# A change to a kernel

A Trainium2 kernel in raw Bass. Each change is traced through the code before it is run; then its result is given, and at the end why.

## The inputs

From the reference program:

~~~python
kernel_name = 'mk_prb_d1_jaxref_r4_6372e9'
_drawn_inputs = setup_inputs
def setup_inputs(seed: int=0):
    np.random.seed(seed)
    _w = jnp.asarray
    def _L0_attn_setup():
        import jax, jax.numpy as jnp
        import numpy as np
        EMBED_DIM = 256
        NUM_HEADS = 16
        HEAD_DIM = EMBED_DIM // NUM_HEADS
        NUM_FEATS = 64
        YAT_EPS = 0.1
        BATCH = 4
        SEQ = 1024
        def _spherical_features(x, projection):
            x_norm = x / (jnp.linalg.norm(x, axis=-1, keepdims=True) + 1e-08)
            proj = jnp.einsum('bhsd,hfd->bhsf', x_norm, projection)
            return jax.nn.relu(proj) + YAT_EPS
        key = jax.random.key(seed)
        ks = jax.random.split(key, 6)
        s = 1.0 / np.sqrt(EMBED_DIM)
        return {'x': jax.random.normal(ks[0], (BATCH, SEQ, EMBED_DIM), jnp.float32), 'Wq': jax.random.normal(ks[1], (EMBED_DIM, EMBED_DIM), jnp.float32) * s, 'bq': jnp.zeros((EMBED_DIM,), jnp.float32), 'Wk': jax.random.normal(ks[2], (EMBED_DIM, EMBED_DIM), jnp.float32) * s, 'bk': jnp.zeros((EMBED_DIM,), jnp.float32), 'Wv': jax.random.normal(ks[3], (EMBED_DIM, EMBED_DIM), jnp.float32) * s, 'bv': jnp.zeros((EMBED_DIM,), jnp.float32), 'Wo': jax.random.normal(ks[4], (EMBED_DIM, EMBED_DIM), jnp.float32) * s, 'bo': jnp.zeros((EMBED_DIM,), jnp.float32), 'projection': jax.random.normal(ks[5], (NUM_HEADS, NUM_FEATS, HEAD_DIM), jnp.float32)}
    _L0_attn_in = _L0_attn_setup()
    def _L0_ffn_setup():
        import jax, jax.numpy as jnp
        import numpy as np
        NUM_EXPERTS = 8
        TOP_K = 2
        CAP_RATIO = 1.25
        INIT_STD = 0.02
        key = jax.random.key(seed)
        k1, k2, k3, k4 = jax.random.split(key, 4)
        B, T, H, F = (4, 512, 256, 1024)
        x = jax.random.normal(k1, (B, T, H), jnp.float32)
        router_w = jax.random.normal(k2, (NUM_EXPERTS, H), jnp.float32) * INIT_STD
        w1 = jax.random.normal(k3, (NUM_EXPERTS, H, F), jnp.float32) * INIT_STD
        w2 = jax.random.normal(k4, (NUM_EXPERTS, F, H), jnp.float32) * INIT_STD
        return {'x': x, 'router_w': router_w, 'w1': w1, 'w2': w2}
    _L0_ffn_in = _L0_ffn_setup()
    _d = {'L0_attn_x': _L0_attn_in['x'], 'L0_attn_Wq': _L0_attn_in['Wq'], 'L0_attn_bq': _L0_attn_in['bq'], 'L0_attn_Wk': _L0_attn_in['Wk'], 'L0_attn_bk': _L0_attn_in['bk'], 'L0_attn_Wv': _L0_attn_in['Wv'], 'L0_attn_bv': _L0_attn_in['bv'], 'L0_attn_Wo': _L0_attn_in['Wo'], 'L0_attn_bo': _L0_attn_in['bo'], 'L0_attn_projection': _L0_attn_in['projection'], 'L0_ffn_router_w': _L0_ffn_in['router_w'], 'L0_ffn_w1': _L0_ffn_in['w1'], 'L0_ffn_w2': _L0_ffn_in['w2']}
    _x0 = _d['L0_attn_x']
    _d['L0_attn_x'] = jax.random.normal(jax.random.fold_in(jax.random.key(seed), 1), (8, 1024, 256), dtype=_x0.dtype)
    del _x0
    return _d
def setup_inputs(seed=0):
    import zlib
    import numpy as np
    out = dict(_drawn_inputs(seed))
    spreads = {'L0_attn_bq': (0.0, 0.8),
     'L0_attn_bk': (0.0, 0.8),
     'L0_attn_bv': (0.0, 0.1),
     'L0_attn_bo': (0.0, 0.1)}
    factors = {'L0_attn_Wq': 5.889, 'L0_attn_Wk': 5.289, 'L0_attn_Wv': 2.89, 'L0_attn_projection': 8.0}
    for name, (base, spread) in spreads.items():
        noise = np.random.default_rng([zlib.crc32(name.encode()), seed]).standard_normal(out[name].shape)
        drawn = base * np.exp(spread * noise) if base else spread * noise
        out[name] = jnp.asarray(drawn.astype(out[name].dtype))
    for name, factor in factors.items():
        out[name] = (out[name] * factor).astype(out[name].dtype)
    return out
~~~

## The kernel

This version passes the check below. Parts that the changes do not touch are left out, as marked.

~~~python
from contextlib import ExitStack
import concourse.bass as bass
from concourse import mybir
P = 128
B, S, D = 8, 1024, 256
H, HD, F = 16, 16, 64
E, TOPK, FF = 8, 2, 1024
N = B * S
CAP = int(1.25 * N * TOPK / E) + 1
NT = S // P
HT = NT // 2
HS = HT * P
KC = D // P
PAIRS = H // 2
KVW = 2 * (HD + 1)
WCOLS = 3 * D + E
TS = 256
# ... lines 18 to 22 left out
GRP = 8
# ... lines 24 to 28 left out
W_SCALE = 16.0
R_SCALE = 256.0
# ... lines 31 to 34 left out
F32, F16, I32, U32 = mybir.dt.float32, mybir.dt.float16, mybir.dt.int32, mybir.dt.uint32
# ... lines 36 to 38 left out
PASSES = ((0, 0), (0, 1), (1, 0))
LANES = ((0, 1), (2, 3))
def prep(*names):
    return [("prep", n) for n in names]
# ... lines 43 to 50 stand in the diff
NTH = {use: n + 1 for part in (PREP, TAIL) for n, use in enumerate(part)}
# ... lines 52 to 58 stand in the diff
def reads(use, b):
    same = [u for u in (PREP if use[0] == "prep" else TAIL) if reader(u[1]) == reader(use[1])]
    return b * len(same) + same.index(use) + 1
SEQ = ([(u[0], u[1], 0) for u in PREP]
       + [(u[0], u[1], b + (u[0] == "prep")) for b in range(B - 1) for u in BODY]
# ... lines 64 to 68 left out
class Chain:
    def __init__(self, sem, per):
        self.sem, self.per = sem, per
    def start(self, eng, b):
        self.eng, self.base, self.n = eng, b * self.per, 0
    def step(self, ins):
        self.n += 1
        ins.then_inc(self.sem, 1)
    def wait(self):
        self.eng.wait_ge(self.sem, self.base + self.n)
    def link(self, ins):
        self.step(ins)
        self.wait()
    def end(self):
        assert self.n == self.per, (self.n, self.per)
def moe_attention(nc, x, Wq, bq, Wk, bk, Wv, bv, Wo, bo, proj_t, router_t, w1, w2, out):
# ... lines 85 to 87 left out
    meta = nc.dram_tensor("slot_table", [META_ROWS, 2], I32, kind="Internal").ap()
    wsplit = nc.dram_tensor("experts_split", [E, P, 4, 2, 1024], F16, kind="Internal").ap()
    with ExitStack() as ctx:
        def sb(name, shape, dt):
            return ctx.enter_context(nc.sbuf_tensor(name, shape, dt))
        def sem(name):
            return ctx.enter_context(nc.semaphore(name))
        bank = [ctx.enter_context(nc.psum_tensor(f"bank{i}", [P, 512], F32)) for i in range(8)]
        small = [bank[0], bank[1], bank[6]]
        big = bank[2:6]
        kvbank = bank[7]
        w_hl = sb("w_hl", [P, 2, KC, WCOLS], F16)
        wo_hl = sb("wo_hl", [P, 2, KC, D], F16)
        p_hl = sb("p_hl", [P, 2, KC, 512], F16)
        ident16 = sb("ident16", [P, P], F16)
        ident32 = sb("ident32", [P, P], F32)
        tri = sb("tri", [P, P], F16)
        ones16 = sb("ones16", [P, P], F16)
        cfeat = sb("cfeat", [P, P], F32)
        hsel = sb("hsel", [P, 32], F32)
        iota_e = sb("iota_e", [P, E], F32)
        iota_i = sb("iota_i", [P, 256], I32)
# ... lines 110 to 117 stand in the diff
        xg = sb("xg", [P, XR, 2, 2 * D], F16)
        AREA = 16384 + 166528 + 3072
        EXPERT = 4 * 2 * 1024
        area = sb("area", [P, AREA // 4], F32)
        cursor = [EXPERT // 2]
        def view(shape, dt):
            n = 1
            for k in shape:
                n *= k
            words = n * (2 if dt == F16 else 4) // 4
            a = area[:, cursor[0]:cursor[0] + words]
            cursor[0] += words
            assert cursor[0] * 4 <= AREA, cursor[0] * 4
            if dt != F32:
                a = a.bitcast(dt)
            names = "abcd"[:len(shape)]
            if len(shape) > 1:
                a = a.rearrange(f"p ({' '.join(names)}) -> p {' '.join(names)}", **dict(zip(names, shape)))
            return a
        x_in = [view([HT, D], F32) for _ in range(2)]
# ... lines 138 to 144 stand in the diff
        v32 = view([NT, D + E], F32)
        vp = view([NT, H, 32], F32)
        vsum = view([H, HD + 1], F32)
# ... lines 148 to 151 left out
        rq = view([PAIRS, 2, HS], F16)
        kvt = view([256], F32)
        cs_b = view([H, HD + 1], F32)
# ... lines 155 to 160 stand in the diff
        norm = view([2, HT, 4, 8], F32)
        rn = view([HT, 2, 8], F32)
        nd = view([HT, H, HD + 1], F32)
        dn = view([HT, H], F32)
        o_hl = view([HT, 2, D], F16)
        oT = view([HT, 2 * KC, P], F16)
        osb = [view([2, D], F32) for _ in range(2)]
        w_raw = [view([1024], F32) for _ in range(2)]
        w_st = [view([2, 1024], F16) for _ in range(2)]
        bn = view([NT, 6], F32)
        mv = view([NT, 2], F32)
        va = view([NT], F32)
        vy = view([NT], F32)
# ... lines 174 to 179 stand in the diff
        mx = view([NT, 8], F32)
        mi = view([NT, 8], U32)
        ix = view([2, NT], F32)
        oh = view([2, NT, E], F32)
        m16 = view([NT + 1, E], F16)
# ... lines 185 to 195 left out
        vtmp = view([4, D], F32)
        stage = rq.rearrange("p a b c -> p (a b c)").bitcast(F32)
# ... lines 198 to 205 stand in the diff
        dump_i = oh.bitcast(I32)[:, :, 0, :]
        we = area[:, 0:E * EXPERT // 2].bitcast(F16)
        cursor[0] = E * EXPERT // 2
        moe_xT = [view([2 * KC, TS], F16) for _ in range(XT)]
        h32 = [view([2, TS], F32) for _ in range(4)]
# ... lines 211 to 217 stand in the diff
        w_ready = sem("w_ready")
        zero_stored = sem("zero_stored")
        norm_guess = sem("norm_guess")
        pool_norm = sem("pool_norm")
        norm_ready = sem("norm_ready")
# ... lines 223 to 233 left out
        prep_filled, attn_filled = sem("prep_filled"), sem("attn_filled")
        prep_read, attn_read = sem("prep_read"), sem("attn_read")
        prep_taken, attn_taken = sem("prep_taken"), sem("attn_taken")
# ... lines 237 to 243 stand in the diff
        vsum_ready = sem("vsum_ready")
        feat_filled = sem("feat_filled")
# ... lines 246 to 262 left out
        dve_prep, dve_attn, dve_table = sem("dve_prep"), sem("dve_attn"), sem("dve_table")
# ... lines 264 to 274 left out
        def small_ap(phase, part, name, b, eng=None):
            i, before = small_use((part, name), b)
            if eng is not None and before is not None:
                use = before[0:2]
                eng.wait_ge(read[use[0], reader(use[1])], reads(use, before[2]))
            return small[i]
        def nth(part, name, b):
            return b * PER[part] + NTH[(part, name)]
        def wait_read(eng, part, name, b, wait=None):
            (wait or (lambda e, s_, v_: e.wait_ge(s_, v_)))(eng, read[part, reader(name)], reads((part, name), b))
# ... lines 285 to 319 left out
        def sp_turn(sp, b, phase, x_next=True):
# ... lines 321 to 350 left out
        def _(sp):
            for half in range(2):
                sp.dma_start(x_in[half], xrows[half * HS:(half + 1) * HS, :].rearrange("(t p) d -> p t d", p=P)) \
                    .then_inc(x_loaded[half], 16)
            for n, w in enumerate((Wq, Wk, Wv)):
# ... lines 356 to 362 stand in the diff
                             allow_slow_non_contiguous=True).then_inc(weights_loaded, 16)
            sp.wait_ge(proj_zeroed, 1)
            per_head = proj_t.rearrange("(m l) d f -> l d m f", m=KC)
            for l in range(H // KC):
                sp.dma_start(raw_p[l * HD:(l + 1) * HD, :, l * F:(l + 1) * F], per_head[l]).then_inc(proj_loaded, 16)
# ... lines 368 to 383 stand in the diff
            sp_turn(sp, B - 2, "body", x_next=False)
            for n in range(2):
                sp.wait_ge(w_out[n], 16 * 2 * (E - 1))
            for e in range(E):
                if e == 1:
# ... lines 389 to 391 left out
                    wait_read(sp, "attn", "out3", B - 1)
# ... lines 393 to 405 left out
        def w_high(act, e, c, first=False):
# ... lines 407 to 409 left out
            nc.scalar.activation(w_raw[c % 2], w_raw[c % 2], ACT.Copy, scale=R_SCALE).then_inc(w_scaled, 1)
            hold(act, w_scaled, e * 4 + c + 1)
# ... lines 412 to 429 stand in the diff
                act.wait_ge(feat_filled, b * FEAT_USES + n + 1)
                if j == 0 and g >= 2:
                    act.wait_ge(kv_tile_done, b * NT + 2 * (g - 1))
                nc.scalar.activation(rk[g % 2][:, :, :, j * P:(j + 1) * P],
                                     big[j][:, :].rearrange("p (t m f) -> p t m f", t=2, m=KC), ACT.Relu).then_inc(feat_relu, 1)
        def q_relu(act, b, half):
            for p_ in range(PAIRS):
                n = 2 * NT + half * PAIRS + p_
                act.wait_ge(feat_filled, b * FEAT_USES + n + 1)
                nc.scalar.activation(rq[:, p_, 0, :], big[n % BIG_BANKS][:, :], ACT.Relu).then_inc(feat_relu, 1)
        def take(act, phase, part, name, b):
            act.wait_ge(filled[part], nth(part, name, b))
            return small_ap(phase, part, name, b)
        def xn_high(act, b, half, first=False):
# ... lines 444 to 446 left out
            nc.scalar.copy(xhl[half][:, :, 0, :], xn).then_inc(xn_split, 1)
        def xT_copy(act, phase, b, half):
            for j in range(2):
                src = f16(take(act, phase, "prep", f"xT{2 * half + j}", b)).rearrange("p (t c q) -> p c t q", t=2, c=4)
                dst = xT[half].rearrange("p c (t q) -> p c t q", q=P)[:, :, 2 * j:2 * j + 2, :]
# ... lines 452 to 457 stand in the diff
                wait_read(act, "attn", f"out{2 * half + 1}", b - 1)
            for t in range(HT):
                n = half * HT + t
                ins = nc.scalar.activation(resid[:, n, :], x_in[half][:, t, :], ACT.Identity, bias=shift[:, n:n + 1],
# ... lines 462 to 470 stand in the diff
            nc.scalar.copy(o_hl.rearrange("p t l (h d) -> p l t h d", h=H)[:, 0], nd[:, :, :, 0:HD]).then_inc(o_high, 1)
        def oT_copy(act, phase, b, half):
            for j in range(2):
                src = f16(take(act, phase, "attn", f"oT{2 * half + j}", b)).rearrange("p (t c q) -> p t c q", t=2, c=4)
                nc.scalar.copy(oT[:, 2 * j:2 * j + 2], src).then_inc(attn_taken, 1)
        def act_turn(act, b, phase, first=False):
# ... lines 477 to 481 left out
            nc.scalar.activation(eg, dl, ACT.Exp, scale=1.0 / R_SCALE).then_inc(gate_exp, 1)
# ... lines 483 to 499 left out
            act.wait_ge(attn_filled, nth("attn", f"ab{HT - 1}", b))
# ... lines 501 to 508 left out
            if body:
# ... lines 510 to 515 stand in the diff
                v_copy(act, phase, b + 1, 3)
            if body:
# ... lines 518 to 525 left out
        def silu(act, t, u, first):
            for j in range(4):
# ... lines 528 to 530 left out
                nc.scalar.activation(h32[j].rearrange("p a b -> p (a b)"), big[j][:, :], ACT.Silu,
                                     scale=1.0 / R_SCALE).then_inc(mh_silu, 1)
        def y_scale(act, t, u, first):
# ... lines 534 to 537 left out
            for a in range(2):
                nc.scalar.activation(y_sb[u % 2][:, a, :], yb[:, a * D:(a + 1) * D], ACT.Copy,
                                     scale=mt[:, u % GRP, a, 1:2].bitcast(F32)).then_inc(my_read, 1)
        @block.scalar
        def _(act):
# ... lines 543 to 547 left out
            qk_read_half(act, 0, 0, 0, 2)
            xT_copy(act, "first", 0, 1)
# ... lines 550 to 555 stand in the diff
            v_copy(act, "first", 0, HT)
            v_copy(act, "first", 0, HT + 1)
# ... lines 558 to 562 left out
            wait_read(act, "attn", "out3", B - 1)
# ... lines 564 to 576 left out
        def qk_project(pe, b, half, first):
            for n in range(4):
# ... lines 579 to 585 stand in the diff
                    wait_read(pe, "prep", f"xT{2 * half + 1}", b)
                for i, (wl, xl) in enumerate(PASSES):
                    for k in range(KC):
                        c0 = side * D + m * P
                        mm = nc.tensor.matmul(big[n][:, :], w_hl[:, wl, k, c0:c0 + P], xT[half][:, xl * KC + k, :],
                                              start=(i == 0 and k == 0), stop=(i == 2 and k == KC - 1))
                mm.then_inc(qk_filled, 1)
        def x_transpose(pe, phase, b, half):
            pe.wait_ge(xl_split, b * 2 + half + 1)
            for j in range(2):
# ... lines 596 to 598 left out
                for tl in range(2):
                    for hl in range(2):
                        for k in range(KC):
                            mm = nc.tensor.transpose(dst[:, tl, hl * KC + k, :],
                                                     xhl[half][:, 2 * j + tl, hl, k * P:(k + 1) * P], ident16[:, :])
                mm.then_inc(prep_filled, 1)
        def v_project(pe, phase, b, t):
            half, tl = t // HT, t % HT
            dst = small_ap(phase, "prep", f"v{t}", b, pe)
            for i, (xl, wl) in enumerate(PASSES):
# ... lines 609 to 625 stand in the diff
                pe.wait_ge(qk_split, b * QK_USES + g // 2 * 4 + 4)
            for lanes in LANES:
# ... lines 628 to 634 stand in the diff
                    tok = ((2 * g + tl) % HT) * P
                    for m in range(KC):
                        c = (tl * KC + m) * P
                        for i, (kl, pl) in enumerate(PASSES):
                            for j in lanes:
                                rows_ = slice(32 * j, 32 * j + 32)
                                mm = nc.tensor.matmul(big[j][:, c:c + P], k_hl[g // 2][rows_, m, kl, tok:tok + P],
# ... lines 642 to 648 stand in the diff
            for m in range(KC):
                for s in range(2):
                    for j in range(4):
                        h = 8 * m + 2 * j + s
                        c = 2 * m + s
                        mm = nc.tensor.matmul(kvbank[32 * j:32 * j + 32, c * F:(c + 1) * F], vp[:, t, h, :],
                                              rk[t // 2 % 2][:, t % 2, m, (2 * j + s) * F:(2 * j + s + 1) * F],
                                              start=(t == 0 and c == 0), stop=(t == NT - 1), skip_group_check=True)
            mm.then_inc(kv_tile_done, 1)
        def q_features(pe, b, half, m):
            for lanes in LANES:
                for j in lanes:
                    n = 2 * NT + half * PAIRS + m * 4 + j
                    if half == 0 and m == 0:
                        pe.wait_ge(feat_relu, b * FEAT_USES + n - BIG_BANKS + 1)
                    else:
                        pe.wait_ge(qf_split, b * QF_USES + n - 2 * NT - BIG_BANKS + 1)
                for i, (pl, ql) in enumerate(PASSES):
                    for j in lanes:
# ... lines 668 to 670 left out
                        if i == 2:
                            mm.then_inc(feat_filled, 1)
        def attend(pe, phase, b, t):
# ... lines 674 to 678 left out
            for p_ in range(PAIRS):
                for i, (rl, kl) in enumerate(PASSES):
                    mm = nc.tensor.matmul(dst[:, p_ * KVW:(p_ + 1) * KVW], rq[:, p_, rl, tl * P:(tl + 1) * P],
                                          kv_hl[:, kl, p_, :], start=(i == 0), stop=(i == 2))
            mm.then_inc(attn_filled, 1)
        def o_transpose(pe, phase, b, half):
            for j in range(2):
# ... lines 686 to 688 left out
                for tl in range(2):
                    for hl in range(2):
                        for m in range(KC):
                            mm = nc.tensor.transpose(dst[:, tl, hl * KC + m, :],
                                                     o_hl[:, 2 * j + tl, hl, m * P:(m + 1) * P], ident16[:, :])
                mm.then_inc(attn_filled, 1)
        def o_project(pe, phase, b, half):
# ... lines 696 to 701 stand in the diff
                        for m in range(KC):
                            mm = nc.tensor.matmul(dst[:, tl * D:(tl + 1) * D], oT[:, 2 * j + tl, ol * KC + m, :],
                                                  wo_hl[:, wl, m, :], start=False,
                                              stop=(tl == 1 and i == 2 and m == KC - 1))
                mm.then_inc(attn_filled, 1)
        def count_ranks(pe, phase, b):
# ... lines 708 to 711 left out
            for s in range(1, NT + 1):
                mm = nc.tensor.matmul(dst[:, s * E:(NT + 1) * E], ones16[:, :], m16f[:, 0:(NT + 1 - s) * E],
                                      start=False, stop=(s == NT), skip_group_check=True)
            mm.then_inc(attn_filled, 1)
# ... lines 716 to 764 left out
        def v_and_squares(pe, phase, b, half, attended=None):
            v_project(pe, phase, b, half * HT)
            v_project(pe, phase, b, half * HT + 1)
            if attended is not None:
# ... lines 769 to 778 stand in the diff
            pe.wait_ge(rows_turned[t % XT], (t // XT + 1) * 32)
            for j in range(4):
                if not first:
                    pe.wait_ge(mh_silu, t * 4 + j - 3)
                for i2 in range(2):
                    c = 2 * j + i2
                    for i, (wl, xl) in enumerate(PASSES):
                        for k in range(KC):
                            mm = nc.tensor.matmul(
# ... lines 788 to 790 left out
                mm.then_inc(mh_filled, 1)
        def expert_out(pe, t, u, first):
# ... lines 793 to 797 left out
            for a in range(2):
                for c in range(FF // P):
                    for i, (hl, wl) in enumerate(PASSES):
                        off = (2 + c // 4) * 2048 + wl * 1024 + (c % 4) * D
                        mm = nc.tensor.matmul(yb[:, a * D:(a + 1) * D], hT[u % 2][:, c, hl, a * P:(a + 1) * P],
                                              we[:, bass.ds(e * EXPERT + off, D)],
                                              start=(c == 0 and i == 0), stop=(c == FF // P - 1 and i == 2))
            mm.then_inc(my_filled, 1)
        @block.tensor
        def _(pe):
            pe.wait_ge(pool_first, 20)
            x_transpose(pe, "first", 0, 0)
# ... lines 810 to 820 stand in the diff
            pe_turn(pe, B - 1, "tail")
            wait_read(pe, "attn", "out3", B - 1)
# ... lines 823 to 834 left out
        def w_low(pool, e, c):
            hold(pool, w_hi, e * 4 + c + 1)
            nc.gpsimd.tensor_tensor(w_st[c % 2][:, 1, :], w_raw[c % 2], w_st[c % 2][:, 0, :], ALU.subtract).then_inc(w_lo, 1)
        def x_low(pool, b, half):
            hold(pool, xn_split, b * 2 + half + 1)
            nc.gpsimd.tensor_tensor(xhl[half][:, :, 1, :], xn, xhl[half][:, :, 0, :], ALU.subtract).then_inc(xl_split, 1)
        def v_total(pool, b):
            wait_read(pool, "prep", "v7", b, hold)
            nc.gpsimd.tensor_tensor(vtmp, v32[:, 0:4, 0:D], v32[:, 4:8, 0:D], ALU.add).then_inc(pool_prep, 1)
            hold(pool, pool_prep, b * 2 + 1)
            nc.gpsimd.tensor_tensor(vtmp[:, 0:2, :], vtmp[:, 0:2, :], vtmp[:, 2:4, :], ALU.add).then_inc(pool_prep, 1)
            hold(pool, pool_prep, b * 2 + 2)
            nc.gpsimd.tensor_tensor(vsum[:, :, 0:HD], vtmp[:, 0, :].rearrange("p (h d) -> p h d", h=H),
                                    vtmp[:, 1, :].rearrange("p (h d) -> p h d", h=H), ALU.add).then_inc(vsum_ready, 1)
        def norm_refine(pool, b, half):
            g = nc.gpsimd
            steps = [(b * 2 + half) * 13]
            def link(ins, apart=False):
                ins.then_inc(pool_norm, 1)
                steps[0] += 1
                if apart:
                    hold(pool, pool_norm, steps[0])
                else:
                    pool.wait_ge(pool_norm, steps[0])
            hold(pool, norm_guess, b * 2 + half + 1)
            for _ in range(3):
                link(g.tensor_tensor(nu, nsq, ny, ALU.mult))
                link(g.tensor_tensor(nu, nu, ny, ALU.mult), apart=True)
# ... lines 863 to 869 stand in the diff
                k, t = n // NT, n % NT
                nc.gpsimd.indirect_dma_start(meta, bass.IndirectOffsetOnAxis(slot_i[:, k, t:t + 1], 0),
                                             rec[:, k, t, :], None).then_inc(meta_stored, 16)
        def pool_turn(pool, b, phase):
# ... lines 874 to 878 left out
            if not body:
                scatter(pool, b)
                w_low(pool, b, 2)
                w_low(pool, b, 3)
                return
# ... lines 884 to 896 stand in the diff
            ch = Chain(pool_first, 20)
            ch.start(pool, 0)
            ch.step(g.memset(clear, 0))
            ch.step(g.memset(zero_rows, 0.0))
# ... lines 901 to 985 left out
        def rsqrt_guess(ch, y, a, u, ready=None):
# ... lines 987 to 992 left out
        def rsqrt(ch, y, a, u):
            rsqrt_guess(ch, y, a, u)
            for _ in range(3):
# ... lines 996 to 1002 stand in the diff
            for t in range(NT):
                chp.step(v.bn_stats(bn[:, t, :], x_in[t // HT][:, t % HT, :]))
            hold(dve, dve_prep, chp.base + chp.n)
            for t in range(NT):
                chp.step(v.bn_aggr(mv[:, t, :], bn[:, t, :]))
        def row_factors(dve):
            chp.wait()
            chp.link(v.tensor_scalar(va, mv[:, :, 1], 1e-5, None, ALU.add))
            rsqrt(chp, vy, va, vu)
            v.tensor_scalar(grow, vy, 1.0, None, ALU.add).then_inc(resid_scales, 1)
            v.scalar_tensor_tensor(shift, mv[:, :, 0], -1.0, vy, ALU.mult, ALU.mult).then_inc(resid_scales, 1)
        def normalise_rows(dve, b, half, first=False):
# ... lines 1015 to 1023 left out
        def drain(dve, phase, part, name, b):
            dve.wait_ge(filled[part], nth(part, name, b))
            return small_ap(phase, part, name, b)
        def qk_halves(dve, b, half, n0=0, n1=4):
# ... lines 1028 to 1040 stand in the diff
            wait_read(dve, "prep", f"v{half * 4 + 3}", b)
            dst = vp[:, ts]
            rnf = rn.rearrange("p t g e -> p t (g e)").unsqueeze(3)
            dve.wait_ge(norm_ready, b * 2 + half + 1)
            ch.link(v.reciprocal(rn, norm[:, half, :, 2:4, :]))
            ch.step(v.tensor_copy(dst[:, :, :, HD:HD + 1], rnf))
            v.tensor_tensor(dst[:, :, :, 0:HD], v32[:, ts, 0:D].rearrange("p t (h d) -> p t h d", d=HD),
                            rnf.broadcast_to([P, HT, H, HD]), ALU.mult).then_inc(vp_ready, 1)
        def choose(dve, b):
            wait_read(dve, "prep", "v7", b, hold)
# ... lines 1051 to 1053 left out
            cha.wait()
            v.tensor_tensor(dl, mx[:, :, 1], mx[:, :, 0], ALU.subtract).then_inc(gate_in, 1)
            for t in range(NT):
                cha.step(v.max_index(mi[:, t, :], mx[:, t, :], lg[:, t, :]))
            cha.wait()
# ... lines 1059 to 1062 left out
            v.tensor_tensor(m16[:, 0:NT, :], oh[:, 0], oh[:, 1], ALU.add).then_inc(masks_ready, 1)
# ... lines 1064 to 1107 left out
        def constant_part(dve, b, half):
# ... lines 1109 to 1112 left out
            for t in range(HT):
                ins = v.tensor_tensor(nd[:, t], norm[:, half, t, 0:2, :].rearrange("p g e -> p (g e)").unsqueeze(2)
# ... lines 1115 to 1143 left out
        def dve_turn(dve, b, phase, first=False):
# ... lines 1145 to 1202 left out
            def take(*shape):
                n = 1
                for k in shape:
                    n *= k
                a = tb[0:1, at[0]:at[0] + n]
                at[0] += n
                if len(shape) == 2:
                    a = a.rearrange("p (a b) -> p a b", a=shape[0])
                return a
# ... lines 1212 to 1236 left out
        def hidden_split(dve, t, u):
            for j in range(4):
                dve.wait_ge(mh_silu, t * 4 + j + 1)
                v.tensor_scalar(hT[u % 2][:, 2 * j:2 * j + 2, 0, :], h32[j], H_SCALE, None, ALU.mult).then_inc(mh_step, 1)
                dve.wait_ge(mh_step, t * 4 + j + 1)
                v.scalar_tensor_tensor(hT[u % 2][:, 2 * j:2 * j + 2, 1, :], h32[j], H_SCALE, hT[u % 2][:, 2 * j:2 * j + 2, 0, :],
                                       ALU.mult, ALU.subtract).then_inc(mh_split, 1)
        @block.vector
        def _(dve):
# ... lines 1246 to 1248 left out
            ch.step(v.memset(carry[:, :], 0.0))
            ch.step(v.memset(m16[:, NT, :], 0.0))
            chp.start(dve, 0)
            row_sums(dve, 0)
# ... lines 1253 to 1262 stand in the diff
            for n, (c, scale) in enumerate(columns):
                ins = v.scalar_tensor_tensor(w_hl[:, 1, :, c], raw_w[:, :, c], scale, w_hl[:, 0, :, c], ALU.mult, ALU.subtract)
                if n == 0:
                    ch.step(ins)
# ... lines 1267 to 1279 left out
            for n, (dst, src, scale) in enumerate(scaled):
                ins = v.scalar_tensor_tensor(dst[:, 1], src, scale, dst[:, 0], ALU.mult, ALU.subtract)
                if n == 0:
                    ch.step(ins)
            ins.then_inc(consts_ready, 1)
            for half in range(2):
                qk_halves(dve, 0, half)
                if half == 1:
# ... lines 1288 to 1293 stand in the diff
            dve_turn(dve, B - 1, "tail")
            wait_read(dve, "attn", "out3", B - 1)
# ... lines 1296 to 1327 left out
~~~

## The check

Each version is built for the chip and then run in the instruction-level simulator with its race detector on. The run must end, and the outputs must be finite and agree with the reference within bounds. A version can fail by a data race, a semaphore race, a deadlock, NaN or inf, wrong values, a read of memory that it has not written, or a refusal by the build. The simulator fills memory that was never written with NaN and refuses most reads of bytes that still belong to an earlier tile. The race detector takes semaphore waits and drains, with what follows from them, as order. Queue order serves between TensorE's matmuls and transposes, except in the row-tile case below; on another engine it does not order a compute instruction's write after an earlier compute instruction's read, whatever the distance. It also counts as data races, when nothing orders them, two engines on one PSUM bank and 32-partition quadrant, reads included; two matmuls from different row tiles of one tiling mode into one bank and quadrant; and two Pool instructions in which different Q7 cores both read or both write the same 16 partitions, the cores being counted from each operand's start partition. A wait on an engine's compute instruction covers its earlier compute instructions. Most reads of SBUF or PSUM bytes last written under another tensor's name are refused, padding included.

## Change 1, to the kernel above

~~~diff
--- before.py
+++ after.py
@@ -43,8 +43,8 @@
 def attn(*names):
     return [("attn", n) for n in names]
 BODY = (attn("rank", "vsum", "kvT") + prep("xT0", "xT1") + attn("cn", "ab0", "ab1", "ab2", "ab3") + prep("xT2", "xT3")
-        + attn("oT0", "oT1", "ab4", "ab5", "ab6", "ab7") + prep("v0", "v1", "nrm0", "v2", "v3")
-        + attn("out0", "out1", "oT2", "oT3") + prep("v4", "v5") + attn("out2", "out3") + prep("v6", "v7", "nrm1"))
+        + attn("oT0", "oT1", "ab4", "ab5", "ab6", "ab7") + prep("v0", "v1", "nrm0", "v2", "nrmT0", "v3")
+        + attn("out0", "out1", "oT2", "oT3") + prep("v4", "v5") + attn("out2", "out3") + prep("v6", "nrm1", "v7", "nrmT1"))
 PREP = [u for u in BODY if u[0] == "prep"]
 TAIL = [u for u in BODY if u[0] == "attn"]
 PER = {"prep": len(PREP), "attn": len(TAIL)}
@@ -52,7 +52,7 @@
 RANK_AT = {"body": 3, "tail": 1}
 SMALL_BANKS = 3
 BIG_BANKS = 4
-ACT_READS = {"xT0", "xT1", "xT2", "xT3", "oT0", "oT1", "oT2", "oT3", "vsum", "cn"} | {f"v{t}" for t in range(NT)}
+ACT_READS = {"xT0", "xT1", "xT2", "xT3", "oT0", "oT1", "oT2", "oT3", "nrm0", "nrm1", "vsum", "cn"} | {f"v{t}" for t in range(NT)}
 QK_USES, FEAT_USES, QF_USES = 2 * 4, 2 * NT + 2 * PAIRS, 2 * PAIRS
 def reader(name):
     return "act" if name in ACT_READS else "dve"
@@ -110,8 +110,9 @@
         tok_f = sb("tok_f", [P, NT], F32)
         dump_f = sb("dump_f", [P, 2, NT], F32)
         bqk = sb("bqk", [P, 2, KC], F32)
-        bv_hl = sb("bv_hl", [1, 2, D], F16)
-        bv_two = sb("bv_two", [2, D], F16)
+        bqk_w = sb("bqk_w", [P, 2, KC], F32)
+        bv_col = sb("bv_col", [P, KC], F32)
+        bv_hl = sb("bv_hl", [P, 2, KC], F16)
         carry = sb("carry", [P, E], F32)
         mt = sb("mt", [P, GRP, 2, 2], I32)
         tab = sb("tab", [1, 2, MT], I32)
@@ -138,7 +139,6 @@
         xn = view([HT, D], F32)
         xhl = [view([HT, 2, D], F16) for _ in range(2)]
         xT = [view([2 * KC, HS], F16) for _ in range(2)]
-        q32 = [view([HS], F32) for _ in range(3)]
         q_hl = [view([KC, 2, HS], F16) for _ in range(2)]
         k_hl = [view([KC, 2, HS], F16) for _ in range(2)]
         sq = view([2, KC, HS], F32)
@@ -155,6 +155,7 @@
         kvf = view([PAIRS, KVW], F32)
         kv_hl = view([2, PAIRS, KVW], F16)
         cn_b = view([H, HD + 1], F32)
+        nT = view([HS], F32)
         nsq = view([HT, 4, 8], F32)
         ny = view([HT, 4, 8], F32)
         nu = view([HT, 4, 8], F32)
@@ -174,6 +175,7 @@
         vu = view([NT], F32)
         grow = view([NT], F32)
         shift = view([NT], F32)
+        bo_row = view([D], F32)[0:1, :]
         bo_hl = view([2, D], F16)
         bo_two = view([2 * D], F16)
         r_ones = view([P], F16)
@@ -198,8 +200,6 @@
         raw_w = stage[:, 0:KC * WCOLS].rearrange("p (k n) -> p k n", k=KC)
         raw_o = stage[:, KC * WCOLS:KC * (WCOLS + D)].rearrange("p (k n) -> p k n", k=KC)
         raw_p = stage[:, KC * (WCOLS + D):KC * (WCOLS + D + 512)].rearrange("p (m n) -> p m n", m=KC)
-        bv_row = stage[0:1, KC * (WCOLS + D + 512):KC * (WCOLS + D + 512) + D]
-        bo_row = stage[0:1, KC * (WCOLS + D + 512) + D:KC * (WCOLS + D + 512) + 2 * D]
         clear = rk_near[:, 0].rearrange("p a b -> p (a b)").bitcast(I32)[:, 0:2 * DUMP // P]
         zero_rows = rk_near[:, 1].rearrange("p a b -> p (a b)").bitcast(F16)[:, 0:2 * D]
         tok_i = v32.bitcast(I32)[:, 0, 0:NT]
@@ -211,7 +211,7 @@
         hT = [view([FF // P, 2, TS], F16) for _ in range(2)]
         y_sb = [view([2, D], F32) for _ in range(2)]
         weights_loaded = sem("weights_loaded")
-        bias_split, bias_placed = sem("bias_split"), sem("bias_placed")
+        bias_through, bias_split, bias_placed = sem("bias_through"), sem("bias_split"), sem("bias_placed")
         proj_zeroed = sem("proj_zeroed")
         proj_loaded = sem("proj_loaded")
         consts_ready = sem("consts_ready")
@@ -237,7 +237,7 @@
         filled = {"prep": prep_filled, "attn": attn_filled}
         read = {("prep", "dve"): prep_read, ("attn", "dve"): attn_read, ("prep", "act"): prep_taken, ("attn", "act"): attn_taken}
         qk_filled = sem("qk_filled")
-        qk_read = sem("qk_read")
+        qk_high = sem("qk_high")
         qk_squared = sem("qk_squared")
         qk_split = sem("qk_split")
         vp_ready = sem("vp_ready")
@@ -356,7 +356,7 @@
                 sp.dma_start(raw_w[:, :, n * D:(n + 1) * D], w.rearrange("(k p) n -> p k n", p=P)).then_inc(weights_loaded, 16)
             sp.dma_start(raw_w[:, :, 3 * D:], router_t.rearrange("(k p) n -> p k n", p=P)).then_inc(weights_loaded, 16)
             sp.dma_start(raw_o, Wo.rearrange("(k p) n -> p k n", p=P)).then_inc(weights_loaded, 16)
-            sp.dma_start(bv_row, bv.rearrange("(a n) -> a n", a=1)).then_inc(weights_loaded, 16)
+            sp.dma_start(bv_col[:, :], bv.rearrange("(k p) -> p k", p=P), allow_slow_non_contiguous=True).then_inc(weights_loaded, 16)
             sp.dma_start(bo_row, bo.rearrange("(a n) -> a n", a=1)).then_inc(weights_loaded, 16)
             for n, v_ in enumerate((bq, bk)):
                 sp.dma_start(bqk[:, n, :], v_.rearrange("(k p) -> p k", p=P),
@@ -368,16 +368,15 @@
             sp.wait_ge(slots_cleared, 1)
             sp.dma_start(meta[0:DUMP, :].rearrange("(p a) c -> p (a c)", p=P), clear[:, 0:2 * DUMP // P]).then_inc(table_cleared, 16)
             sp.dma_start(xs[N:N + P, :], zero_rows).then_inc(zero_stored, 16)
-            sp.wait_ge(bias_split, 1)
-            for hl in range(2):
-                sp.dma_start(bv_two[hl:hl + 1, :], bv_hl[:, hl, :]).then_inc(bias_placed, 16)
-                for side in range(2):
-                    sp.dma_start(bo_two[hl:hl + 1, side * D:(side + 1) * D], bo_hl[0:1, hl, :]).then_inc(bias_placed, 16)
             sp.wait_ge(consts_ready, 1)
             for half in range(2):
                 xs_store(sp, 0, half)
                 x_load(sp, 1, half)
                 w_load(sp, 0, half)
+            sp.wait_ge(bias_split, 1)
+            for hl in range(2):
+                for side in range(2):
+                    sp.dma_start(bo_two[hl:hl + 1, side * D:(side + 1) * D], bo_hl[0:1, hl, :]).then_inc(bias_placed, 16)
             sp_turn(sp, 0, "body")
             for b in range(1, B - 2):
                 sp_turn(sp, b, "body")
@@ -412,18 +411,12 @@
             nc.scalar.activation(w_st[c % 2][:, 0, :], w_raw[c % 2], ACT.Copy).then_inc(w_hi, 1)
         def qk_read_half(act, b, half, n0=0, n1=4):
             for n in range(n0, n1):
-                t = half * 4 + n
                 side, m = n // 2, n % 2
-                act.wait_ge(qk_filled, b * QK_USES + t + 1)
-                held = half * 4 + (0, -2, -1, 1)[n]
-                if held > 0:
-                    act.wait_ge(qk_split, b * QK_USES + held)
-                elif not isinstance(b, int) or b > 0:
-                    act.wait_ge(qk_split, (b - 1) * QK_USES + QK_USES + held)
-                nc.scalar.activation(q32[n % 3], big[n % BIG_BANKS][:, :], ACT.Identity, bias=bqk[:, side, m:m + 1],
-                                     scale=1.0 / W_SCALE).then_inc(qk_read, 1)
-                act.wait_ge(qk_read, b * QK_USES + t + 1)
-                nc.scalar.activation(sq[:, side, m, :], q32[n % 3], ACT.Square).then_inc(qk_squared, 1)
+                act.wait_ge(qk_filled, b * QK_USES + half * 4 + n + 1)
+                nc.scalar.activation(sq[:, side, m, :], big[n][:, :], ACT.Square,
+                                     bias=bqk_w[:, side, m:m + 1]).then_inc(qk_squared, 1)
+                nc.scalar.activation((q_hl, k_hl)[side][half][:, m, 0, :], big[n][:, :], ACT.Identity,
+                                     bias=bqk_w[:, side, m:m + 1]).then_inc(qk_high, 1)
         def k_relu(act, b, g):
             for j in range(4):
                 n = g * 4 + j
@@ -452,6 +445,8 @@
                 nc.scalar.copy(dst, src).then_inc(prep_taken, 1)
         def v_copy(act, phase, b, t):
             nc.scalar.copy(v32[:, t, :], take(act, phase, "prep", f"v{t}", b)[:, 0:D + E]).then_inc(prep_taken, 1)
+        def squares_copy(act, phase, b, half):
+            nc.scalar.copy(nT, take(act, phase, "prep", f"nrm{half}", b)[:, :]).then_inc(prep_taken, 1)
         def resid_rows(act, b, half):
             act.wait_ge(resid_scales, b * 2 + 2)
             if b > 0:
@@ -462,9 +457,10 @@
                                            scale=grow[:, n:n + 1])
             ins.then_inc(resid_ready, 1)
         def last_copies(act, phase, b):
+            v_copy(act, phase, b, HT + 2)
+            squares_copy(act, phase, b, 1)
+            v_copy(act, phase, b, HT + 3)
             resid_rows(act, b, 0)
-            v_copy(act, phase, b, HT + 2)
-            v_copy(act, phase, b, HT + 3)
             resid_rows(act, b, 1)
         def o_hi(act, b, half):
             act.wait_ge(o_ready, b * 2 + half + 1)
@@ -510,6 +506,7 @@
                 qk_read_half(act, b + 1, 0, 2, 4)
                 v_copy(act, phase, b + 1, 0)
                 v_copy(act, phase, b + 1, 1)
+                squares_copy(act, phase, b + 1, 0)
                 v_copy(act, phase, b + 1, 2)
             o_hi(act, b, 1)
             if body:
@@ -550,6 +547,7 @@
             qk_read_half(act, 0, 0, 2, 4)
             v_copy(act, "first", 0, 0)
             v_copy(act, "first", 0, 1)
+            squares_copy(act, "first", 0, 0)
             v_copy(act, "first", 0, 2)
             v_copy(act, "first", 0, 3)
             qk_read_half(act, 0, 1)
@@ -579,7 +577,7 @@
                 t = half * 4 + n
                 side, m = n // 2, n % 2
                 if half == 1:
-                    pe.wait_ge(qk_read, b * QK_USES + n + 1)
+                    pe.wait_ge(qk_split, b * QK_USES + n + 1)
                 elif not first:
                     pe.wait_ge(qf_split, (b - 1) * QF_USES + 12 + n + 1)
                 if n == 0:
@@ -609,17 +607,18 @@
                 for k in range(KC):
                     mm = nc.tensor.matmul(dst[:, 0:D + E], xT[half][:, xl * KC + k, tl * P:(tl + 1) * P],
                                           w_hl[:, wl, k, 2 * D:], start=(i == 0 and k == 0), stop=(i == 2 and k == KC - 1))
-                    if i == 0 and k == 0:
-                        nc.tensor.matmul(dst[:, 0:D], ones16[0:2, :], bv_two[:, :], start=False, stop=False)
             mm.then_inc(prep_filled, 1)
         def square_sums(pe, phase, b, half):
             dst = small_ap(phase, "prep", f"nrm{half}", b, pe)
             pe.wait_ge(qk_squared, b * QK_USES + half * 4 + 4)
+            for g in range(4):
+                mm = nc.tensor.matmul(dst[32 * g:32 * g + 32, :], hsel[:, :], sq[:, g // 2, g % 2, :], start=True, stop=True)
+            mm.then_inc(prep_filled, 1)
+        def square_turn(pe, phase, b, half):
+            dst = small_ap(phase, "prep", f"nrmT{half}", b, pe)
+            wait_read(pe, "prep", f"nrm{half}", b)
             for t in range(HT):
-                for g in range(4):
-                    c = (t * 4 + g) * 8
-                    mm = nc.tensor.matmul(dst[:, c:c + 8], sq[:, g // 2, g % 2, t * P:(t + 1) * P], hsel[:, 0:8],
-                                          start=True, stop=True)
+                mm = nc.tensor.transpose(dst[:, t * P:(t + 1) * P], nT[:, t * P:(t + 1) * P], ident32[:, :])
             mm.then_inc(prep_filled, 1)
         def k_features(pe, b, g):
             if g % 2 == 0:
@@ -628,7 +627,7 @@
                 for j in lanes:
                     n = g * 4 + j
                     if g == 0:
-                        pe.wait_ge(qk_read, b * QK_USES + 4 + n + 1)
+                        pe.wait_ge(qk_split, b * QK_USES + 4 + n + 1)
                     else:
                         pe.wait_ge(feat_relu, b * FEAT_USES + n - BIG_BANKS + 1)
                 for tl in range(2):
@@ -642,7 +641,15 @@
                                                       p_hl[rows_, pl, m, j * P:(j + 1) * P], start=(i == 0), stop=(i == 2))
                                 if tl == 1 and m == KC - 1 and i == 2:
                                     mm.then_inc(feat_filled, 1)
+        def bias_project(pe):
+            for i, (bl, wl) in enumerate(PASSES):
+                for m in range(KC):
+                    mm = nc.tensor.matmul(kvbank[0:1, 0:D], bv_hl[:, bl, m:m + 1], wo_hl[:, wl, m, :],
+                                          start=(i == 0 and m == 0), stop=(i == 2 and m == KC - 1))
+            mm.then_inc(bias_through, 1)
         def kv_sum(pe, b, t):
+            if b == 0 and t == 0:
+                pe.wait_ge(bias_split, 1)
             pe.wait_ge(feat_relu, b * FEAT_USES + t // 2 * 4 + 4)
             if t % HT == 0:
                 pe.wait_ge(vp_ready, b * 2 + t // HT + 1)
@@ -696,6 +703,8 @@
             for j in range(2):
                 dst = small_ap(phase, "attn", f"out{2 * half + j}", b, pe)
                 wait_read(pe, "attn", f"oT{2 * half + j}", b)
+                if b == 0 and half == 0 and j == 0:
+                    pe.wait_ge(bias_placed, 16 * 4)
                 nc.tensor.matmul(dst[:, :], r_ones[0:2, :], bo_two[0:2, :], start=True, stop=False)
                 for tl in range(2):
                     for i, (ol, wl) in enumerate(PASSES):
@@ -769,10 +778,14 @@
                 o_project(pe, phase, attended, 1)
             if half == 0:
                 square_sums(pe, phase, b, half)
-            v_project(pe, phase, b, half * HT + 2)
-            v_project(pe, phase, b, half * HT + 3)
-            if half == 1:
+                v_project(pe, phase, b, 2)
+                square_turn(pe, phase, b, half)
+                v_project(pe, phase, b, 3)
+            else:
+                v_project(pe, phase, b, HT + 2)
                 square_sums(pe, phase, b, half)
+                v_project(pe, phase, b, HT + 3)
+                square_turn(pe, phase, b, half)
         def hidden(pe, t, u, first):
             e = pe.value_load(tab[0:1, 0, bass.ds(t, 1)], min_val=0, max_val=E - 1)
             hold(pe, experts_in, e * 16 + 16)
@@ -810,11 +823,11 @@
             pe.wait_ge(w_ready, 1)
             qk_project(pe, 0, 0, True)
             x_transpose(pe, "first", 0, 1)
-            pe.wait_ge(bias_placed, 16 * 6)
             v_and_squares(pe, "first", 0, 0)
             qk_project(pe, 0, 1, True)
             v_and_squares(pe, "first", 0, 1)
             pe.wait_ge(consts_ready, 1)
+            bias_project(pe)
             pe_turn(pe, 0, "body")
             for b in range(1, B - 1):
                 pe_turn(pe, b, "body")
@@ -863,7 +876,7 @@
                 link(g.tensor_scalar(nu, nu, -0.5, 1.5, ALU.mult, ALU.add))
                 link(g.tensor_tensor(ny, ny, nu, ALU.mult))
             link(g.tensor_tensor(nu, nsq, ny, ALU.mult), apart=True)
-            g.tensor_scalar(norm[:, half], nu, 1e-8, None, ALU.add).then_inc(norm_ready, 1)
+            g.tensor_scalar(norm[:, half], nu, 1e-8 * W_SCALE, None, ALU.add).then_inc(norm_ready, 1)
         def scatter(pool, b, n0=0, n1=TOPK * NT):
             pool.wait_ge(slots_ready, b + 1)
             for n in range(n0, n1):
@@ -884,13 +897,12 @@
             x_low(pool, b + 1, 1)
             w_low(pool, b, 2)
             pool.wait_ge(attn_filled, nth("attn", f"ab{NT - 1}", b))
-            scatter(pool, b, 0, 4)
+            scatter(pool, b, 0, 8)
             norm_refine(pool, b + 1, 0)
-            scatter(pool, b, 4, 12)
+            scatter(pool, b, 8, 16)
             w_low(pool, b, 3)
             norm_refine(pool, b + 1, 1)
             v_total(pool, b + 1)
-            scatter(pool, b, 12, 16)
         @block.gpsimd
         def _(pool):
             g = nc.gpsimd
@@ -996,7 +1008,7 @@
                 ch.link(v.tensor_tensor(u, a, y, ALU.mult))
                 ch.link(v.scalar_tensor_tensor(u, u, -0.5, y, ALU.mult, ALU.mult))
                 ch.link(v.scalar_tensor_tensor(y, u, 1.5, y, ALU.add, ALU.mult))
-        chp, cha = Chain(dve_prep, 28 + 2 * (3 + 4 + 1) + 2), Chain(dve_attn, 18 + 2 + 16 + 1 + 2 * (4 + 2))
+        chp, cha = Chain(dve_prep, 28 + 2 * (3 + 1) + 2), Chain(dve_attn, 18 + 2 + 16 + 1 + 2 * (4 + 2))
         def row_sums(dve, b):
             for half in range(2):
                 hold(dve, x_loaded[half], (b + 1) * 16)
@@ -1028,13 +1040,13 @@
             for n in range(n0, n1):
                 side, m = n // 2, n % 2
                 dst = (q_hl, k_hl)[side][half]
-                dve.wait_ge(qk_read, b * QK_USES + half * 4 + n + 1)
-                chp.link(v.tensor_copy(dst[:, m, 0, :], q32[n % 3]))
-                v.tensor_tensor(dst[:, m, 1, :], q32[n % 3], dst[:, m, 0, :], ALU.subtract).then_inc(qk_split, 1)
+                dve.wait_ge(qk_high, b * QK_USES + half * 4 + n + 1)
+                v.scalar_tensor_tensor(dst[:, m, 1, :], big[n][:, :], bqk_w[:, side, m:m + 1], dst[:, m, 0, :],
+                                       ALU.add, ALU.subtract).then_inc(qk_split, 1)
         def norms(dve, phase, b, half):
-            src = drain(dve, phase, "prep", f"nrm{half}", b)[:, 0:HT * 32].rearrange("p (t g c) -> p t g c", t=HT, g=4)
-            v.tensor_copy(nsq, src).then_inc(prep_read, 1)
-            wait_read(dve, "prep", f"nrm{half}", b)
+            src = drain(dve, phase, "prep", f"nrmT{half}", b)[:, :].rearrange("p (t g c) -> p t g c", t=HT, g=4)
+            v.tensor_copy(nsq, src[:, :, :, 0:8]).then_inc(prep_read, 1)
+            wait_read(dve, "prep", f"nrmT{half}", b)
             rsqrt_guess(chp, ny, nsq, nu, ready=norm_guess)
         def v_over_norm(dve, b, half, ch):
             ts = slice(half * HT, (half + 1) * HT)
@@ -1253,10 +1265,10 @@
             row_factors(dve)
             normalise_rows(dve, 0, 0, first=True)
             dve.wait_ge(weights_loaded, 16 * 9)
-            ch.link(v.tensor_scalar(bv_hl[:, 0, :], bv_row, W_SCALE, None, ALU.mult))
-            ch.link(v.tensor_scalar(bo_hl[0:1, 0, :], bo_row, W_SCALE, None, ALU.mult))
-            ch.step(v.scalar_tensor_tensor(bv_hl[:, 1, :], bv_row, W_SCALE, bv_hl[:, 0, :], ALU.mult, ALU.subtract))
-            v.scalar_tensor_tensor(bo_hl[0:1, 1, :], bo_row, W_SCALE, bo_hl[0:1, 0, :], ALU.mult, ALU.subtract).then_inc(bias_split, 1)
+            ch.step(v.tensor_scalar(bqk_w[:, :, :], bqk[:, :, :], W_SCALE, None, ALU.mult))
+            ch.step(v.tensor_scalar(bo_row, bo_row, W_SCALE, None, ALU.mult))
+            ch.link(v.tensor_scalar(bv_hl[:, 0, :], bv_col[:, :], W_SCALE, None, ALU.mult))
+            ch.step(v.scalar_tensor_tensor(bv_hl[:, 1, :], bv_col[:, :], W_SCALE, bv_hl[:, 0, :], ALU.mult, ALU.subtract))
             columns = (slice(0, 3 * D), W_SCALE), (slice(3 * D, WCOLS), R_SCALE)
             for c, scale in columns:
                 ch.link(v.tensor_scalar(w_hl[:, 0, :, c], raw_w[:, :, c], scale, None, ALU.mult))
@@ -1288,6 +1300,10 @@
                     v_over_norm(dve, 0, 0, chp)
                 norms(dve, "first", 0, half)
             chp.end()
+            dve.wait_ge(bias_through, 1)
+            ch.link(v.scalar_tensor_tensor(bo_row, kvbank[0:1, 0:D], 1.0 / R_SCALE, bo_row, ALU.mult, ALU.add))
+            ch.link(v.tensor_copy(bo_hl[0:1, 0, :], bo_row))
+            v.tensor_tensor(bo_hl[0:1, 1, :], bo_row, bo_hl[0:1, 0, :], ALU.subtract).then_inc(bias_split, 1)
             dve_turn(dve, 0, "body", first=True)
             for b in range(1, B - 1):
                 dve_turn(dve, b, "body")
~~~

### Trace

1. The hunks, in order.
- BODY gains `nrmT0` and `nrmT1`; `nrm1` moves before `v7`. ACT_READS gains `nrm0` and `nrm1`.
- SBUF: `bqk_w` and `bv_col` are new, `bv_hl` becomes [P,2,KC], `bv_two` goes. In `area`, `q32` goes while `nT` and a `bo_row` view come in.
- Semaphores: `bias_through` added, `qk_read` replaced by `qk_high`.
- SP: `bv` loads into `bv_col`; the `bo_two` DMAs move later, four in number.
- ACT: `qk_read_half` writes `sq` and the high half of `q_hl`/`k_hl` straight from `big[n]`. `squares_copy` is new and `last_copies` is reordered.
- PE: `qk_project` and `k_features` wait on `qk_split`. The bv matmul goes, `square_sums` is rewritten, `square_turn` and `bias_project` are new, and `kv_sum` and `o_project` gain waits.
- Pool: the epsilon is scaled and the scatter ranges regrouped.
- DVE: chain `chp` shortened, low halves from PSUM, norms from `nrmT`, constants and a bias tail.

2. Order of small-bank uses. PREP is xT0 to xT3, v0, v1, nrm0, v2, nrmT0, v3, v4, v5, v6, nrm1, v7, nrmT1. PE issues v0, v1, `square_sums`, v2, `square_turn`, v3; then v4, v5, v6, `square_sums`, v7, `square_turn`, which agrees. ACT takes v0, v1, nrm0, v2, v3, then v6, nrm1, v7 in `last_copies`, also in list order. DVE takes only nrmT0 and nrmT1. The three banks of the first batch rotate as xT0:0, xT1:1, xT2:2, xT3:0, v0:1, v1:2, nrm0:0, v2:1, nrmT0:2, v3:0, v4:1, v5:2, v6:0, nrm1:1, v7:2, nrmT1:0. v3 waits for nrm0's ACT read, v5 for nrmT0's DVE read. The counts come from the lists, so they follow.

3. `big[n]` shared by ACT and DVE: can they meet in one bank? DVE waits `qk_high >= b*8 + half*4 + n + 1`, raised by the second ACT read of that bank. For n=0, ACT may then be in bank 1 while DVE reads bank 0. PE refills for half 1 after `qk_split >= b*8 + n + 1`, and `k_features` at g=0 after `b*8+4+n+1`. Both imply DVE's read, hence ACT's two reads. No collision.

4. Overwriting `q_hl`/`k_hl`. ACT's write for b+1 follows `qk_filled`, whose matmul waited `qf_split >= b*16+13+n`. At n=0 that is 13, so feature 12 (half 1, m=1) is complete, and PE completes in order, so every k feature and all of half 0's q features are read. `q_hl[1]` is written only after `qk_project` of half 1, later still. `sq` is refilled for half 1 after `qk_filled`, whose matmuls follow `square_sums` of half 0 on PE. Closed.

5. Does PE's stronger wait close a cycle? In the first batch, PE half 1 needs splits 1 to 4. DVE reaches `qk_halves(dve, 0, 0)` after the constants and needs only `qk_high` 1 to 4, which ACT gives before v0. Then `norms` of half 0 needs nrmT0, which PE issues before `qk_project(pe, 0, 1, True)`. No cycle. In the body, the old ACT code for half 1 already waited `qk_split` at 4 and beyond. The body's DVE order is in left-out lines, so it is not settled in print.

6. `square_sums`: `hsel[:, :]` is [128,32] stationary, `sq` moving is [128,512], output partitions are 32g to 32g+31. The full rows give a single row tile; each column group is its own quadrant and each has start=True, so no group clears another's bits (the Trainium skill, PSUM page: the zero region is bank times quadrants). Output is 512 fp32, one bank. Columns 8 to 31 of `hsel` were not used here before; their writer is in left-out Pool lines. If unwritten, the check would refuse it as a read of memory that it has not written; that stays a risk.

7. `nT`: ACT writes [128,512] from a fully written bank. PE waits `wait_read(pe, "prep", "nrm…")` before reading. Half 1's copy waits for `prep_filled` of nrm1, which comes after nrmT0 on PE, so the overwrite is ordered. The transpose puts element 32g+c at column t*128+32g+c; `"p (t g c)"` with `0:8` picks the right heads. `ident32` and the destination are both fp32.

8. Scaling. q and k now carry 16. `sq` carries 256, the norm 16, and epsilon is `1e-8 * W_SCALE`. For k, relu(16 k·p) meets v/(16|k|) and cancels. For q, relu and norm both carry 16 and cancel in numerator over denominator. fp16 range: q elements have std near 5.9, so 94 after scaling. A feature q·p has std near 190 (about 300 for the longest projection), extreme near 1500, times 16 gives 24000 in `rq`, below 65504 if `p_hl` is unscaled. Its scale is in left-out lines; a factor of 16 there would overflow. `k_relu` and `q_relu` apply no compensating scale, which does not decide it.

9. Bias bv folded into bo. The weights sum to one after the denominator, so bv·Wo may be added at the output. `bo_row` becomes 16·bo + K/256. With `bv_hl` at 16 and `wo_hl` at w, K = 16w·bvWo, and 16·bvWo is needed, so w must be 256. Does this contradict the old code? There v32 carries 16, so out has 16w; bo has 16 times `r_ones`, so `r_ones` must equal w. A separate `r_ones` beside `ones16` shows w is not 1, and the name fits R_SCALE. The value is in left-out lines; nothing printed disagrees. Row k*P+p of `bv_col` matches `wo_hl[:, wl, m, :]`.

10. Ordering of the bias path. The first bias constants fall under nine `weights_loaded` DMAs (3+1+1+1+1+2 = 9). `bqk_w` is a `ch.step` covered by the following `ch.link`; ACT sees it through `w_ready` and `qk_filled`. `bv_hl` precedes `consts_ready`. `bias_project` raises `bias_through`; DVE reads `kvbank`, links each dependent op, then raises `bias_split`. `kv_sum` at b=0, t=0 waits for it before touching `kvbank`, and its c=0 start clears each quadrant. PE's earlier work does not need `bias_split`, and SP waits for it only after the x and w loads. `o_project` waits 16*4 = 64, the sum of the four DMAs, before its first read of `bo_two`. No cycle printed.

11. Chain counts. `chp` loses four links per half, 3+4+1 to 3+1. `ch` gains steps; its construction is left out, and no printed `ch.end()` tests it.

12. Pool: `scatter` as 0–8 and 8–16 still issues 16. The 0–4 call already waited `slots_ready >= b+1`, so the larger first group adds no dependency.

13. Space. `area` loses 6144 B for `q32` and gains 2048+1024 B, so it shrinks by 3072; the separate tensors grow by a few bytes, while `bv_two` goes. `bo_row` is no longer in `stage`, so `q_relu`'s later writes to `rq` cannot harm it.

14. Operand legality. The DVE `scalar_tensor_tensor` takes one PSUM tensor, one SBUF tensor and a [P,1] scalar, within the one-PSUM-input rule of the Trainium skill's PSUM page. ACT writes fp16 only to SBUF.

15. Weighing: no fault is established. The riskiest new access is DVE's read of `big[n]` beside ACT and PE, closed by `dve.wait_ge(qk_high, …)` and `pe.wait_ge(qk_split, b * QK_USES + n + 1)`. What remains open is the columns of `hsel`, the scales of `wo_hl` and `p_hl`, and DVE's body order. A pass is the forecast.

Verdict before the run: it passes the check (chance of passing: 77 in 100).

### Result

The version passed the check. It also gave the right result on a Trainium2 chip.

## Why change 1 passed

A near version failed with a data race:

~~~text
PsumBankConflict: PSUM bank conflict (core 0): DVE READ(bank2) and the earlier Activation READ(bank2) both use PSUM bank 2, partitions 0-31, and nothing orders them: the earlier instruction is Activation instruction #6 and engine DVE is only synchronized with Activation instructions through #5.
Prior Instruction I-635 : ACT Activation out=[dt.float32@area_set+15360:[[46496, 128], [1, 512]]] in=[dt.float32@bank2_set:[[512, 128], [1, 512]], dt.float32@bqk_w_set:[[4, 128], [1, 1]], 1, 0] func=ActivationFunctionType.Square  update:S[qk_squared]++1
[cut]
~~~

From that version to this one:

~~~diff
--- before.py
+++ after.py
@@ -414,8 +414,8 @@
                 side, m = n // 2, n % 2
                 act.wait_ge(qk_filled, b * QK_USES + half * 4 + n + 1)
+                nc.scalar.activation(sq[:, side, m, :], big[n][:, :], ACT.Square,
+                                     bias=bqk_w[:, side, m:m + 1]).then_inc(qk_squared, 1)
                 nc.scalar.activation((q_hl, k_hl)[side][half][:, m, 0, :], big[n][:, :], ACT.Identity,
                                      bias=bqk_w[:, side, m:m + 1]).then_inc(qk_high, 1)
-                nc.scalar.activation(sq[:, side, m, :], big[n][:, :], ACT.Square,
-                                     bias=bqk_w[:, side, m:m + 1]).then_inc(qk_squared, 1)
         def k_relu(act, b, g):
             for j in range(4):
@@ -578,5 +578,4 @@
                 side, m = n // 2, n % 2
                 if half == 1:
-                    pe.wait_ge(qk_squared, b * QK_USES + n + 1)
                     pe.wait_ge(qk_split, b * QK_USES + n + 1)
                 elif not first:
@@ -629,5 +628,4 @@
                     n = g * 4 + j
                     if g == 0:
-                        pe.wait_ge(qk_squared, b * QK_USES + 4 + n + 1)
                         pe.wait_ge(qk_split, b * QK_USES + 4 + n + 1)
                     else:
~~~

The easiest place to break was `big[n]`, which ACT now reads twice and DVE reads once. The rule comes from the check, and the Trainium skill's PSUM page states it for the chip too: two engines may not touch one bank and quadrant at once, reads included.

ACT issues the `ACT.Square` read first. The `ACT.Identity` read follows, and only it raises `qk_high`. DVE waits `dve.wait_ge(qk_high, ...)` before its `scalar_tensor_tensor`. By the check, a wait on an engine's compute instruction covers its earlier compute instructions, so this wait covers both ACT reads.

The near version had Identity first, with `qk_high`, and Square after it. DVE was released while Square was still outstanding. The message names exactly that pair: the DVE read of bank2 against the earlier Activation read I-635, a Square that updates `qk_squared`, with DVE synchronized only through #5 while the Square is #6. `bank2` is `big[0]`.

PE's extra waits on `qk_squared` before it refills the banks are redundant in this version. `qk_split` follows DVE's read, which follows `qk_high` and so both ACT reads. The near version had the extra waits in `qk_project` and `k_features`; this one drops them.

The trace in hindsight. The forecast was right. Step 3 decided it: `qk_high` is "raised by the second ACT read of that bank", so DVE's wait covers both reads. Step 13 is false in two clauses. The first is that `area` "shrinks by 3072": `AREA` is a constant that the diff leaves alone, so the tensor keeps its size, and only the bytes that these views take fall by 3072. The second is "the separate tensors grow by a few bytes, while `bv_two` goes". `bv_hl` falls from 1024 to 8 bytes and 512 go with `bv_two`, against 24 new for `bqk_w` and `bv_col`: 1536 becomes 32.

Steps 2, 5, 6, 8, 9 and 11 leaned on left-out lines: bank rotation, the body's DVE order, `hsel` columns 8 to 31, the scales of `p_hl` and `wo_hl`, and the length of `ch`. The pass settles that none of these fails the check on these inputs; it does not print the values.

To carry over. When a change makes a second engine read a PSUM bank that ACT reads more than once, check that the second engine's wait covers ACT's last read of that bank, for example because the semaphore is raised by that read or by a later ACT compute instruction, and not only an earlier one.
